# Closing phase reworked: division folded into the exponent, residual sum accumulated in PSUM by identity matmuls, and layer norm read from PSUM

A Trainium2 kernel in raw Bass, reviewed for correctness before it was run.

## The reference

~~~python
import numpy as np
import jax
import jax.numpy as jnp
def _softmax(x, axis=-1):
    return jax.nn.softmax(x, axis=axis)
def _gelu(x):
    return jax.nn.gelu(x, approximate=True)
def _silu(x):
    return jax.nn.silu(x)
def _sigmoid(x):
    return jax.nn.sigmoid(x)
def _layernorm(x, axis=-1, eps=1e-05):
    m = jnp.mean(x, axis=axis, keepdims=True)
    v = jnp.var(x, axis=axis, keepdims=True)
    return (x - m) / jnp.sqrt(v + eps)
def _scatter_add(tgt, idx, src, axis=0):
    return tgt.at[idx].add(src)
def _segment_sum(src, seg, n):
    return jax.ops.segment_sum(src, seg, n)
kernel_name = 'mk_gnn_resnorm_d1_gnn_r8_8cd8c2'
def setup_inputs(seed: int=0):
    np.random.seed(seed)
    _w = jnp.asarray
    def _rec_inputs():
        import jax
        import jax.numpy as jnp
        _gk = jax.random.key(seed)
        x = -0.000202 + 1 * jax.random.normal(jax.random.fold_in(_gk, 1), (6250, 128), jnp.float32)
        _s = jax.random.randint(jax.random.fold_in(_gk, 2), (100000,), 0, 6250, jnp.int32)
        _d = jax.random.randint(jax.random.fold_in(_gk, 3), (100000,), 0, 6250, jnp.int32)
        _loop = jnp.arange(6250, dtype=jnp.int32)
        src = jnp.concatenate([_s, _d, _loop])
        dst = jnp.concatenate([_d, _s, _loop])
        _o = jnp.argsort(dst, stable=True)
        src = src[_o]
        dst = dst[_o]
        edge_attr_128 = -6.47781e-05 + 0.999943 * jax.random.normal(jax.random.fold_in(_gk, 11), (206250, 128), jnp.float32)
        return (x, src, dst, edge_attr_128)
    x, src, dst, edge_attr_128 = _rec_inputs()
    def _L0_gnn_setup():
        import jax, jax.numpy as jnp
        import numpy as np
        N_NODES = 6250
        N_EDGES = 200000
        F = 128
        UNITS = 128
        def leaky_relu2(x):
            return jnp.where(x > 0, x, 0.2 * x)
        def glorot(key, shape):
            lim = np.sqrt(6.0 / (shape[0] + shape[1]))
            return jax.random.uniform(key, shape, jnp.float32, -lim, lim)
        key = jax.random.key(seed)
        ks = jax.random.split(key, 8)
        node = jax.random.normal(ks[0], (N_NODES, F), jnp.float32)
        edge = jax.random.normal(ks[1], (N_EDGES, F), jnp.float32)
        edge_index = jax.random.randint(ks[2], (N_EDGES, 2), 0, N_NODES, jnp.int64)
        W_lin = glorot(ks[3], (F, UNITS))
        b_lin = jnp.zeros((UNITS,), jnp.float32)
        W_att = glorot(ks[4], (2 * F, UNITS))
        b_att = jnp.zeros((UNITS,), jnp.float32)
        w_alpha = glorot(ks[5], (UNITS, 1))
        return {'node': node, 'edge': edge, 'edge_index': edge_index, 'W_lin': W_lin, 'b_lin': b_lin, 'W_att': W_att, 'b_att': b_att, 'w_alpha': w_alpha}
    _L0_gnn_all = _L0_gnn_setup()
    _L0_gnn_in = {k: v for k, v in _L0_gnn_all.items() if k in ('W_lin', 'b_lin', 'W_att', 'b_att', 'w_alpha')}
    del _L0_gnn_all
    return {'x': x, 'src': src, 'dst': dst, 'edge_attr_128': edge_attr_128, 'L0_gnn_W_lin': _L0_gnn_in['W_lin'], 'L0_gnn_b_lin': _L0_gnn_in['b_lin'], 'L0_gnn_W_att': _L0_gnn_in['W_att'], 'L0_gnn_b_att': _L0_gnn_in['b_att'], 'L0_gnn_w_alpha': _L0_gnn_in['w_alpha']}
def reference(x, src, dst, edge_attr_128, L0_gnn_W_lin, L0_gnn_b_lin, L0_gnn_W_att, L0_gnn_b_att, L0_gnn_w_alpha):
    import jax
    import jax.numpy as jnp
    def _L0_gnn_ref(node, edge, edge_index, W_lin, b_lin, W_att, b_att, w_alpha):
        import jax, jax.numpy as jnp
        import numpy as np
        N_NODES = 6250
        N_EDGES = 200000
        F = 128
        UNITS = 128
        def leaky_relu2(x):
            return jnp.where(x > 0, x, 0.2 * x)
        def glorot(key, shape):
            lim = np.sqrt(6.0 / (shape[0] + shape[1]))
            return jax.random.uniform(key, shape, jnp.float32, -lim, lim)
        recv = edge_index[:, 0]
        send = edge_index[:, 1]
        n_in = node[recv]
        n_out = node[send]
        wn_out = n_out @ W_lin + b_lin
        e_ij = leaky_relu2(jnp.concatenate([n_in, n_out], axis=-1) @ W_att + b_att)
        a_ij = (e_ij @ w_alpha)[:, 0]
        seg_max = jax.ops.segment_max(a_ij, recv, num_segments=N_NODES)
        seg_max = jnp.where(jnp.isfinite(seg_max), seg_max, 0.0)
        a_exp = jnp.exp(a_ij - seg_max[recv])
        denom = jax.ops.segment_sum(a_exp, recv, num_segments=N_NODES)
        alpha = a_exp / jnp.maximum(denom[recv], 1e-12)
        n_i = jax.ops.segment_sum(alpha[:, None] * wn_out, recv, num_segments=N_NODES)
        return jax.nn.elu(n_i)
    edge_index_t = jnp.stack([src, dst], axis=1)
    x = _layernorm(x + _L0_gnn_ref(x, edge_attr_128, edge_index_t, L0_gnn_W_lin, L0_gnn_b_lin, L0_gnn_W_att, L0_gnn_b_att, L0_gnn_w_alpha), axis=-1)
    return x
_drawn_inputs = setup_inputs
def setup_inputs(seed=0):
    import zlib
    import numpy as np
    out = dict(_drawn_inputs(seed))
    spreads = {'L0_gnn_b_lin': (0.0, 0.1), 'L0_gnn_b_att': (0.0, 0.8)}
    factors = {}
    for name, (base, spread) in spreads.items():
        noise = np.random.default_rng([zlib.crc32(name.encode()), seed]).standard_normal(out[name].shape)
        drawn = base * np.exp(spread * noise) if base else spread * noise
        out[name] = jnp.asarray(drawn.astype(out[name].dtype))
    for name, factor in factors.items():
        out[name] = (out[name] * factor).astype(out[name].dtype)
    return out
~~~

## The kernel before

This version passed the check below.

Parts that the change does not touch are left out, as marked.

~~~python
from contextlib import ExitStack
import concourse.bass as bass
from concourse import mybir
F32 = mybir.dt.float32
BF16 = mybir.dt.bfloat16
I32 = mybir.dt.int32
ALU = mybir.AluOpType
ACT = mybir.ActivationFunctionType
AX_X = mybir.AxisListType.X
P = 128
BIG = float(2.0 ** 100)
LOW = float(2.0 ** 90)
EPS = 1e-5
SLOPE = 0.2
def gnn_kernel(nc, x, src, dst, w_lin, b_lin, w_att, b_att, w_alpha, out):
    N, F = x.shape
    E = src.shape[0]
    NB = -(-N // P)
    TAIL = N - (NB - 1) * P
    C = 4
    CHUNK = C * P
    PER = 4
    UNIT = P
    U = 8
    R = 2 * F
    PLACE = R + 1
    W = 512
    PIECE = W // 2
    LOCAL = W.bit_length() - 1
    PHASES = LOCAL + P.bit_length() - 1
    UNIT_BITS = UNIT.bit_length() - 1
    PAD_PLACES = NB * (UNIT - 1)
    PROWS = -(-PAD_PLACES // W)
    PC = PROWS * W // P
    PAD_ROW = NB * P
    SENDER_BITS = 13
    BLOCK_BITS = SENDER_BITS + UNIT_BITS
    MARK = 1 << 30
    OPEN = 3
    SETS = OPEN + 1
    WINDOWS = W * P // UNIT
    HALVES = 2
    LEFT = HALVES * (NB - 1)
    KEPT = WINDOWS - LEFT
    NO = KEPT // PER
    LEFT_ROWS = LEFT * UNIT // W
    FULL_ROWS = P - LEFT_ROWS
    FROM = [0] + [W * P + n * FULL_ROWS * W for n in range(OPEN)]
    E_L = E - FROM[OPEN]
    ROWS_L, REST_L = E_L // W, E_L % W
    LEFT_AT = [None] + [FULL_ROWS] * (OPEN - 1) + [ROWS_L + 1]
    PADS_FROM = LEFT_AT[OPEN] + LEFT_ROWS
    NL = -(-((E_L + LEFT * UNIT + PAD_PLACES) // UNIT) // PER)
    NCHS = [NO] * OPEN + [NL]
    BEGIN = [NO * s for s in range(SETS)]
    NCH = sum(NCHS)
    EACH_LEFT = LEFT * UNIT // P
# ... lines 58 to 77 left out
    PAD_AT = ends_in[0]
    SORTED = [(starts_in[runs_of(s) - 1] + stages_of(s, runs_of(s) - 1)) % 2 for s in range(SETS)]
    PREPARING = 3
    COUNTING = 11
    PADDING = 10
    GAP = 1
    LANE_RING = 4
    ROWS_EACH = 8
    ROW_CHUNKS = -(-UNIT // ROWS_EACH)
    RING_S = 2
    COUNTS_S = 4
# ... lines 89 to 97 left out
    SORT_FROM, SORTED_AT = [None, 1], [None]
# ... lines 99 to 114 left out
    blocks_at = {at + 1: s for at, s in senders_at.items()}
    EMPTY_AT = SORTED_AT[OPEN - 1] + 3
    PADS_AT = SORT_FROM[OPEN] + PREPARING + COUNTING + LOCAL * (LOCAL - 1) // 4 + PADDING - 1
    TOTALS_AT = SORT_FROM[OPEN] + PREPARING + COUNTING + 1
    RAW_AT, LAST_AT, COUNT_AT = 12, 20, 23
    entry_at = {BEGIN[s] + 2: s for s in range(OPEN)}
    absent_at = {BEGIN[s] + 4: s for s in range(OPEN)}
    carry_at = {BEGIN[s] + 6: s for s in range(OPEN)}
    GROUPS = PER
    GROUP = KEPT // GROUPS
    boundary_at = {BEGIN[s + 1] - 3: s for s in range(OPEN)}
    group_at = {BEGIN[s] + NO // GROUPS * (g + 1) + 1: (s, g) for s in range(OPEN) for g in range(GROUPS - 1)}
    X_LESS_AT = 100
    single_no = {k: n for n, k in enumerate(range(ROW_CHUNKS - 1, NCH, ROW_CHUNKS))}
    single_of = {n: k for k, n in single_no.items()}
    units_by_pool = {k: [c for c in range(C) if c < C - 1 or k not in single_no] for k in range(NCH)}
    come = [0] * NCH
    for k in range(NCH):
        come[k] = (come[k - U] if k >= U else 0) + 16 * len(units_by_pool[k])
    assert all(at + U + 2 < BEGIN[s] for at, s in senders_at.items())
    assert all(at < BEGIN[s + 1] - 4 for at, s in group_at.items() for s in [s[0]])
    aside_no = {}
    for name in (("rows", 0), ("order", 0), ("cols", 0)):
        aside_no[name] = len(aside_no) + 1
    for k in range(NCH):
# ... lines 140 to 147 left out
    QUADS = -(-NB // 4)
    PAIRS = -(-NB // 2)
    TABLE_BEFORE = [0, 1, 2, 3, 4, 5, 6, 7, 8]
    TABLE_BEHIND = {1: [9, 10], 3: [11, 12], 5: [13, 14], 6: [15], 7: [16, 17], 8: [18, 19], 9: [20, 21], 10: [22, 23]}
    TABLE_LAST = [24]
    table = nc.dram_tensor("qv_table", [(NB + 1) * P, R], F32, kind="Internal").ap()
    flat_table = table.rearrange("n r -> (n r)")
    pads_dram = nc.dram_tensor("pads", [P, PC], F32, kind="Internal").ap()
    sorted_dram = [nc.dram_tensor(f"windows{s}", [WINDOWS, UNIT], F32, kind="Internal").ap() for s in range(OPEN)]
    lanes_dram = [nc.dram_tensor(f"lane_list{s}", [P * W], BF16, kind="Internal").ap() for s in range(SETS)]
    with ExitStack() as ctx:
        def sb(name, shape, dt):
            return ctx.enter_context(nc.sbuf_tensor(name, shape, dt))
        def psum(name, shape, dt):
            return ctx.enter_context(nc.psum_tensor(name, shape, dt))
        def sem(name):
            return ctx.enter_context(nc.semaphore(name))
# ... lines 165 to 261 left out
        stats = spare[:, 0:6 * NB].rearrange("p (b s) -> p b s", s=6)
        moments = spare[:, 6 * NB:8 * NB].rearrange("p (b s) -> p b s", s=2)
        early = rows[:].rearrange("p u c r -> p (u c r)")
        qv_out = early[:, 0:4 * R].rearrange("p (s n r) -> p s n r", s=2, r=R)
        xT = early[:, 4 * R:4 * R + 8 * P].rearrange("p (s c) -> p s c", s=2)
        elu_work = early[:, 0:NB * F].rearrange("p (b f) -> p b f", f=F)
        turned_ps = psum("turned_ps", [P, 4 * CHUNK], F32)
        aside = turned_ps[:, 0:CHUNK]
        weights_ps = turned_ps[:, CHUNK:2 * CHUNK]
        unit_sums_ps = turned_ps[:, 2 * CHUNK:4 * CHUNK].rearrange("p (i c) -> p i c", i=PER)[:, :, 0:F + 1]
        hidden_ps = psum("hidden_ps", [P, 2, CHUNK], F32)
        masked_ps = psum("masked_ps", [P, 2, CHUNK], F32)
        pair_ps = [hidden_ps[:], turned_ps[:, 2 * CHUNK:4 * CHUNK].rearrange("p (n c) -> p n c", n=2)]
        chosen = leaky[:].rearrange("p r e -> p (r e)").bitcast(BF16).rearrange("p (c n) -> p c n", c=PER)
        sender_ints = sloped[:, 0, :].bitcast(I32)
        sender_parts = sloped[:, 1, :].bitcast(BF16).rearrange("p (h n) -> p h n", h=2)
        rows_i = rows_of[:].bitcast(I32)
        kept_i = kept[:].bitcast(I32)
        onehotT_b = onehotT[:].bitcast(BF16).rearrange("p r (e h) -> p r e h", h=2)[:, :, :, 1]
        columns_i = columns[:].bitcast(I32)
        senders_of = senders[:].rearrange("q s (c n) -> q s n c", n=P)
        fresh_at = fresh[:].rearrange("p (u t) -> p u t", t=2)
        new_peaks_at = peaks[:, 2:].rearrange("p (u t) -> p u t", t=2)
        lows_at = lows[:].rearrange("p (u t) -> p u t", t=2)
        filled = sem("filled")
# ... lines 287 to 352 left out
        leaky_ready = sem("leaky_ready")
        masked_done = sem("masked_done")
        unit_low_ready = sem("unit_low_ready")
        new_low_ready = sem("new_low_ready")
        growth_ready = sem("growth_ready")
        weightsT_ready = sem("weightsT_ready")
        weights_done = sem("weights_done")
        weights_ready = sem("weights_ready")
        shrink_ready = sem("shrink_ready")
        low_sums_done = sem("low_sums_done")
        high_sums_done = sem("high_sums_done")
        sums_ready = sem("sums_ready")
        x_less = sem("x_less")
        finish = sem("finish")
        sqrt_done = sem("sqrt_done")
        divided = sem("divided")
        exp_done = sem("exp_done")
        mixed = sem("mixed")
        measured = sem("measured")
        spread = sem("spread")
        normed_a = sem("normed_a")
        normed_v = sem("normed_v")
        stored = sem("stored")
        SLICES = 7
        BY = NB // SLICES
        LEAD = 2
        FILLS = 9
        X_STEP = 4
        assert SLICES * BY == NB
        BATCHES = [(0, 3), (3, 5), (5, 6), (6, 7)]
        LAST_V = 4
        assert BATCHES[-1][1] * BY == NB
        def blocks_of(engine, k, times=1):
            word = nc.values_load_multi_w_load_instructions(
                packed[:, k:k + 1],
                engines=(engine,), min_val=0, max_val=(1 << 30) - 1,
                skip_runtime_bounds_check_because="they are four numbers of blocks of eight bits, each below 64")[1][0]
            turn = times.bit_length() - 1
            return [nc.s_assert_within((word & 63) * times if turn > 8 * n else word >> 8 * n - turn & 63 * times,
                                       0, (NB - 1) * times,
                                       skip_runtime_bounds_check_because="they are numbers of blocks, below NB")
                    for n in range(PER)]
        def rows_at_unit(k, c):
            if c == C - 1 and k in single_no:
                return single_rows[:, single_no[k] % RING_S, :]
            return rows[:, k % U, c, :]
        def fetched_in(n):
            return fetched[n % COUNTS_S], (n // COUNTS_S + 1) * UNIT * 16
        def place(k):
            s = min(k // NO, OPEN)
            return s, k - BEGIN[s]
        block = ctx.enter_context(nc.Block())
        @block.sync
        def _(sp):
            def load_edges(s):
                whole = FULL_ROWS if 0 < s < OPEN else P if s == 0 else ROWS_L
                for side, a in enumerate((src, dst)):
                    sp.dma_start(keys_i[0:whole, side, :],
                                 a[FROM[s]:FROM[s] + whole * W].rearrange("(p c) -> p c", c=W)).then_inc(edges_in[s], 16)
                    if s == OPEN:
                        sp.dma_start(keys_i[ROWS_L:ROWS_L + 1, side, 0:REST_L],
                                     a[E - REST_L:E].rearrange("(p c) -> p c", p=1)).then_inc(edges_in[s], 16)
            load_edges(0)
            sp.wait_ge(filled, 2)
            sp.dma_start(x_sb[:, 0:NB - 1, :],
                         x[0:(NB - 1) * P, :].rearrange("(b p) f -> p b f", p=P)).then_inc(x_in, 16)
            sp.dma_start(x_sb[0:TAIL, NB - 1, :], x[(NB - 1) * P:N, :]).then_inc(x_in, 16)
            for g in range(PAIRS):
                n = min(2, NB - 2 * g)
# ... lines 422 to 426 left out
            def read_kept(s):
                sp.wait_ge(scattered, 64 * (s + 1))
                sp.dma_start(kept[0:NO, :], sorted_dram[s][0:KEPT, :].rearrange("(n c) e -> n (c e)", c=PER)).then_inc(kept_in[s], 16)
                sp.dma_start(firsts[0:GROUP, 0, :].bitcast(F32),
                             sorted_dram[s][0:KEPT, 0:1].rearrange("(g m) e -> m (g e)", m=GROUP), allow_slow_non_contiguous=True).then_inc(firsts_in[s], 16)
                following = sorted_dram[s][1:KEPT + 1, 0:1].rearrange("(g m) e -> m (g e)", m=GROUP)
                sp.dma_start(firsts[0:GROUP - 1, 1, :].bitcast(F32), following[0:GROUP - 1, :],
                             allow_slow_non_contiguous=True).then_inc(firsts_in[s], 16)
                sp.dma_start(firsts[GROUP - 1:GROUP, 1, 0:GROUPS - 1].bitcast(F32),
                             following[GROUP - 1:GROUP, 0:GROUPS - 1], allow_slow_non_contiguous=True).then_inc(firsts_in[s], 16)
            def store_lanes(s):
                sp.wait_ge(lanes_ready, s + 1)
# ... lines 439 to 584 left out
        def _(act):
# ... lines 586 to 635 left out
            def rows_out(s):
# ... lines 637 to 639 left out
                else:
                    act.wait_ge(turned, 2 * (runs_of(0) - 1) + 1)
                    a.activation(rows_of[:], weights_ps, ACT.Copy).then_inc(aside_out, 1)
            def columns_out(s):
                aside_copy(("cols", s), columns[:].rearrange("p (c n) -> p c n", n=P)[:, :, 0:NO],
# ... lines 645 to 648 left out
            def stage_p(k):
                s, n = place(k)
                if n == 0:
                    act.wait_ge(blk_packed, 4 * (s + 1))
                of = blocks_of(mybir.EngineType.Activation, k, F)
                if k >= 2:
                    act.wait_ge(hidden_done, k - 1)
                for c in range(C):
                    last = a.activation(p_unit[:, k % 2, c * F:(c + 1) * F], p_all[:, bass.ds(of[c], F)], ACT.Copy)
                last.then_inc(p_staged, 1)
            def slope(k):
                act.wait_ge(hidden_done, k + 1)
                if k >= 2:
                    act.wait_ge(leaky_ready, k - 1)
                a.activation(sloped[:, k % 2, :], hidden_ps[:, k % 2, :], ACT.Copy, scale=SLOPE).then_inc(sloped_ready, 1)
            def weigh(k):
                if k >= 2:
                    act.wait_ge(weights_done, k - 1)
                act.wait_ge(new_low_ready, k + 1)
                at = place(k)[1] * 2 * PER + 2
                for n in range(PER):
                    unit = slice(n * UNIT, (n + 1) * UNIT)
                    last = a.activation(weightsT[:, k % 2, unit], masked_ps[:, k % 2, unit], ACT.Exp,
                                        bias=peaks[:, at + 2 * n:at + 2 * n + 1])
                last.then_inc(weightsT_ready, 1)
            def lessen(k):
                act.wait_ge(growth_ready, k + 1)
                if k >= 4:
                    act.wait_ge(sums_ready, (k - 3) * PER)
                a.activation(shrink[:, k % 4, :], growth[:, k % 4, :], ACT.Exp, scale=-1.0).then_inc(shrink_ready, 1)
            def copy_weights(k):
                act.wait_ge(weights_done, k + 1)
                if k >= 2:
                    act.wait_ge(high_sums_done, k - 1)
                a.activation(weights[:, k % 2, :], weights_ps, ACT.Copy).then_inc(weights_ready, 1)
            act.wait_ge(p_ready, PAIRS)
            for k in range(2):
                stage_p(k)
# ... lines 687 to 706 left out
            def besides(k):
                if k in turn_at:
                    s, run = turn_at[k]
                    act.wait_ge(aside_ps, aside_no["turn", (s, run)])
                    piece_out(s, run, aside, keys[:, 1 - ends_in[run], :]).then_inc(aside_out, 1)
                if k in rows_at:
# ... lines 713 to 720 left out
                    group_out(*group_at[k])
                if k in boundary_at:
                    s = boundary_at[k]
                    group_out(s, GROUPS - 1)
                    aside_copy(("lows", s), lows_T[:], aside[0:NB, 0:P])
                    aside_copy(("old", s), lows_at[:, 0:NCHS[s + 1] * PER, 0], aside[:, 0:NCHS[s + 1] * PER])
                if COUNT_AT <= k < COUNT_AT + NB:
                    b = k - COUNT_AT
                    act.wait_ge(signed, b + 1)
                    act.wait_ge(raw_ready, 3)
                    a.activation(counting[:], last_blocks[:], ACT.Sign, bias=thresholds[:, b + 1:b + 2],
                                 accum_out=signs[:, b + 1:b + 2]).then_inc(signed, 1)
                b = (k - X_LESS_AT) * X_STEP
                if 0 <= b < NB:
                    at = slice(b, min(b + X_STEP, NB))
                    a.activation(x_sb[:, at, :], x_sb[:, at, :], ACT.Copy, bias=-1.0).then_inc(x_less, 1)
            def group_out(s, g):
                aside_copy(("group", (s, g)), peaks_T[0:GROUP, g, :], aside[0:GROUP, 0:P])
            for k in range(NCH):
                step(k)
            for g in range(SLICES):
                at = slice(g * BY, (g + 1) * BY)
                act.wait_ge(divided, g + 1)
                a.activation(elu_work[:, at, :], sums[:, at, 0:F], ACT.Exp).then_inc(exp_done, 1)
            for n, (first, end) in enumerate(BATCHES):
                at = slice(first * BY, end * BY)
                act.wait_ge(spread, 3 * n + 1)
                a.activation(recip[:, at], recip[:, at], ACT.Sqrt).then_inc(sqrt_done, 1)
                act.wait_ge(spread, 3 * n + 3)
                for b in range(first * BY, min(end * BY, NB - LAST_V)):
                    a.activation(x_sb[:, b, :], x_sb[:, b, :], ACT.Identity, scale=recip[:, b:b + 1],
                                 bias=offset[:, b:b + 1]).then_inc(normed_a, 1)
        @block.tensor
        def _(pe):
            t = nc.tensor
            pe.wait_ge(consts, 6)
            pe.wait_ge(filled, FILLS)
            pe.wait_ge(weights_in, 11 * 16)
            pe.wait_ge(bias_split, 7)
            pe.wait_ge(x_in, 32)
            def turn_x(q):
                if q >= 2:
                    pe.wait_ge(xT_ready, q - 1)
                for n in range(min(4, NB - 4 * q)):
                    mm = t.transpose(masked_ps[:, q % 2, n * P:(n + 1) * P], x_sb[:, 4 * q + n, :], identf[:])
                mm.then_inc(xT_ps, 1)
            def project(g):
                pe.wait_ge(xT_ready, g // 2 + 1)
# ... lines 769 to 771 left out
                for n in range(min(2, NB - 2 * g)):
# ... lines 773 to 775 left out
                    mm = t.matmul(whole, onesb[:], bias_parts[:], start=False, stop=True, skip_group_check=True)
                mm.then_inc(pqv_ps, 1)
            def table_pair(g):
                if g % 2 == 0 and g // 2 + 1 < QUADS:
# ... lines 780 to 786 left out
            for run in range(runs_of(0) - 1):
                for h in (0, 1):
# ... lines 789 to 791 left out
                    for at in range(0, PIECE, P):
                        mm = t.transpose(turned_ps[:, h * CHUNK + at:h * CHUNK + at + P],
                                         keys[:, ends_in[run], h * PIECE + at:h * PIECE + at + P], identf[:])
                    mm.then_inc(turned, 1)
                for g in TABLE_BEHIND.get(run, []):
                    table_pair(g)
            def aside_free(name):
                pe.wait_ge(aside_out, aside_no[name] - 1)
            def turn_rows(s):
# ... lines 801 to 804 left out
                for c in range(C):
                    mm = t.transpose(aside[:, c * P:(c + 1) * P], keys[:, SORTED[s], c * P:(c + 1) * P], identf[:])
                mm.then_inc(aside_ps, 1)
                if s == 0:
                    for c in range(C):
                        mm = t.transpose(weights_ps[:, c * P:(c + 1) * P], keys[:, SORTED[s], c * P:(c + 1) * P], identf[:])
                    mm.then_inc(turned, 1)
            def spread_ranks(s):
                pe.wait_ge(windowed, 7 * s + 7)
                aside_free(("order", s))
                t.matmul(aside, onesf[:], ranks[:], start=True, stop=True).then_inc(aside_ps, 1)
            def turn_kept(s):
                pe.wait_ge(kept_in[s], 16)
                aside_free(("cols", s))
                for c in range(C):
                    mm = t.transpose(aside[:, c * P:c * P + NO], kept[0:NO, c * P:(c + 1) * P], identf[0:NO, 0:NO])
                mm.then_inc(aside_ps, 1)
            def choose_senders():
                pe.wait_ge(aside_out, aside_no["rows", 0])
                pe.wait_ge(parts_made, 5)
                for c in range(PER):
                    pe.wait_ge(chosen_ready, c + 1)
                    for h in (0, 1):
                        mm = t.matmul(weights_ps[:, 0:KEPT], sender_parts[:, h, c * UNIT:(c + 1) * UNIT], chosen[:, c, 0:KEPT],
                                      start=(c == 0 and h == 0), stop=(c == PER - 1 and h == 1))
                mm.then_inc(chosen_ps, 1)
            turn_rows(0)
            spread_ranks(0)
# ... lines 833 to 852 left out
            def mask(k):
# ... lines 854 to 857 left out
                t.matmul(whole, other[:], onehotT_b[:, k % 4, :], start=True, stop=False)
                t.matmul(whole, w_cols[:], leaky[:, k % 2, :], start=False, stop=True).then_inc(masked_done, 1)
            def turn_weights(k):
                pe.wait_ge(weightsT_ready, k + 1)
                if k >= 1:
                    pe.wait_ge(weights_ready, k)
                for c in range(C):
                    mm = t.transpose(weights_ps[:, c * P:(c + 1) * P], weightsT[:, k % 2, c * P:(c + 1) * P], identf[:])
                mm.then_inc(weights_done, 1)
            def unit_sums(k, first, end, done):
                pe.wait_ge(weights_ready, k + 1)
                if k >= 1:
                    pe.wait_ge(sums_ready, (k - 1) * PER + end)
                for c in range(first, end):
                    mm = t.matmul(unit_sums_ps[:, c, :], weights[:, k % 2, c * P:(c + 1) * P],
                                  rows_at_unit(k, c)[:, F:PLACE], start=True, stop=True)
                mm.then_inc(done, 1)
            def low_sums(k):
                unit_sums(k, 0, PER // 2, low_sums_done)
# ... lines 877 to 900 left out
            def besides(k):
                if k in turn_at:
# ... lines 903 to 907 left out
                    for c in range(C):
                        mm = t.transpose(aside[:, c * P:(c + 1) * P], keys[:, ends_in[run], c * P:(c + 1) * P], identf[:])
                    mm.then_inc(aside_ps, 1)
                if k in rows_at:
                    turn_rows(rows_at[k])
# ... lines 913 to 916 left out
                if k == TOTALS_AT:
                    pe.wait_ge(counted, 2 + 2 * 10 + 1)
                    aside_free(("totals", OPEN))
                    t.matmul(aside[:, 0:NB + 1], onesf[:], all_signs[:], start=True, stop=True).then_inc(aside_ps, 1)
                if k in absent_at:
                    s = absent_at[k]
                    pe.wait_ge(lasts_ready, s + 1)
                    aside_free(("absent", s))
                    for g in range(GROUPS):
                        mm = t.matmul(aside[0:NB, 0:1], last_of[0:GROUP, g, :], onesf[0:GROUP, 0:1],
                                      start=(g == 0), stop=(g == GROUPS - 1))
                    mm.then_inc(aside_ps, 1)
                if k in group_at:
                    turn_peaks(*group_at[k])
                if k in boundary_at:
# ... lines 932 to 935 left out
                    for g in range(GROUPS):
                        t.matmul(aside[0:NB, 0:P], last_of[0:GROUP, g, :], peaks_T[0:GROUP, g, :], start=(g == 0), stop=False)
                    t.matmul(aside[0:NB, 0:P], carry[:], lows_T[:], start=False, stop=True).then_inc(aside_ps, 1)
                    pe.wait_ge(unit_block_ready, s + 1)
                    aside_free(("old", s))
                    units = NCHS[s + 1] * PER
                    t.matmul(aside[:, 0:units], lows_T[:], unit_block[:, 0:units], start=True, stop=True).then_inc(aside_ps, 1)
            def turn_peaks(s, g):
                pe.wait_ge(new_low_ready, BEGIN[s] + NO // GROUPS * (g + 1))
                aside_free(("group", (s, g)))
                t.transpose(aside[0:GROUP, 0:P], new_peaks_at[:, g * GROUP:(g + 1) * GROUP, 0], identf[:]).then_inc(aside_ps, 1)
            for k in range(NCH):
                step(k)
        @block.vector
        def _(dve):
            v = nc.vector
            v.memset(bias_f[:], 0.0).then_inc(filled, 1)
            v.memset(x_sb[:, NB - 1, :], 0.0).then_inc(filled, 1)
            v.memset(identf[:], 0.0).then_inc(filled, 1)
            v.memset(other[:], -BIG).then_inc(filled, 1)
            v.memset(onesf[:], 1.0).then_inc(filled, 1)
            v.memset(onesb[:], 1.0).then_inc(filled, 1)
            v.memset(pad_rows[:], 0.0).then_inc(filled, 1)
            v.memset(single_rows[:, :, R:PLACE], 1.0).then_inc(filled, 1)
            v.memset(peaks[:, 0:1], 0.5 * BIG).then_inc(filled, 1)
            dve.wait_ge(consts, 4)
            v.tensor_copy(part_f[:], part_i[:]).then_inc(consts_v, 1)
            v.tensor_copy(window_no[:], window_i[:]).then_inc(consts_v, 1)
            v.tensor_scalar(thresholds[:], block_i[:], -1.0, 0.5, ALU.mult, ALU.add).then_inc(consts_v, 1)
            v.tensor_scalar(bit_i[:], part_i[:], 1, None, ALU.bitwise_and).then_inc(consts_v, 1)
            v.tensor_copy(block_f[:], block_i[:]).then_inc(consts_v, 1)
            v.memset(signs[:, 0:1], float(W)).then_inc(signed, 1)
            dve.wait_ge(consts_v, 4)
            v.tensor_scalar(row_sign[:], bit_i[:], -2.0, 1.0, ALU.mult, ALU.add).then_inc(consts_v, 1)
            v.tensor_scalar(pad_row_bit[:], pad_i[:], LOCAL, 1, ALU.arith_shift_right, ALU.bitwise_and).then_inc(pad_steps, 1)
            v.tensor_scalar(pad_col[:], pad_i[:], W - 1, None, ALU.bitwise_and).then_inc(pad_steps, 1)
            dve.wait_ge(pad_steps, 2)
            v.tensor_scalar(pad_up[:], pad_col[:], -2.0, float(W - 1), ALU.mult, ALU.add).then_inc(pad_steps, 1)
            v.tensor_scalar(pad_turn[:], pad_row_bit[:], -1.0, 1.0, ALU.mult, ALU.add).then_inc(pad_steps, 1)
            v.tensor_scalar(pad_sign[:], pad_row_bit[:], 2.0, -1.0, ALU.mult, ALU.add).then_inc(pad_steps, 1)
            dve.wait_ge(pad_steps, 5)
            v.tensor_tensor(pad_up[:], pad_up[:], pad_turn[:], ALU.mult).then_inc(pad_steps, 1)
            dve.wait_ge(pad_steps, 6)
            v.tensor_tensor(pad_up[:], pad_up[:], pad_i[:], ALU.add).then_inc(pad_steps, 1)
            dve.wait_ge(pad_steps, 7)
            v.tensor_copy(pad_col[:], pad_up[:]).then_inc(pad_steps, 1)
# ... lines 982 to 988 left out
            def pack_keys(s, packing):
                first, second = keys_i[packing, 0, :], keys_i[packing, 1, :]
                v.tensor_scalar(first, first, SENDER_BITS, MARK, ALU.logical_shift_left, ALU.bitwise_or).then_inc(prepared[s], 1)
                dve.wait_ge(prepared[s], 1)
                v.tensor_tensor(first, first, second, ALU.bitwise_or).then_inc(prepared[s], 1)
            def sign_rows(s):
                dve.wait_ge(prepared[s], 2)
                v.tensor_scalar(keys[:, 0, :], keys[:, 0, :], row_sign[:], None, ALU.mult).then_inc(prepared[s], 1)
            def make_pad_rows():
                dve.wait_ge(weights_in, 11 * 16)
                dve.wait_ge(filled, FILLS)
                v.tensor_scalar(pad_rows[:, 0:F], w_row[:], 0.0, -2.0 * LOW, ALU.is_gt, ALU.mult).then_inc(pad_rows_ready, 1)
                dve.wait_ge(pad_rows_ready, 1)
                v.tensor_scalar(pad_rows[:, 0:F], pad_rows[:, 0:F], LOW, None, ALU.add).then_inc(pad_rows_ready, 2)
                v.tensor_scalar(w_cols[:], onesf[:], w_col[:], None, ALU.mult).then_inc(w_cols_ready, 1)
            def compare(src, dst, dist):
                ins, outs = [x.rearrange("p (m t d) -> p m t d", t=2, d=dist) for x in (src, dst)]
# ... lines 1006 to 1013 left out
            def find_windows(s):
                n = 7 * s
                dve.wait_ge(aside_ps if s == 0 else aside_out, aside_no["rows", s])
                windows = (aside if s == 0 else rows_of[:]).rearrange("p (c e) -> p c e", c=PER)
                v.tensor_reduce(limits[:, 0, :], windows, AX_X, ALU.max).then_inc(windowed, 1)
                v.tensor_reduce(limits[:, 1, :], windows, AX_X, ALU.min).then_inc(windowed, 1)
                dve.wait_ge(windowed, n + 2)
                v.tensor_scalar(limit_blocks[:], limits[:].bitcast(I32), BLOCK_BITS, 63, ALU.arith_shift_right,
# ... lines 1022 to 1025 left out
                v.scalar_tensor_tensor(out=rank_block[:], in0=mixed_up[:], scalar=64.0, in1=limit_blocks[:, 0, :],
                                       op0=ALU.mult, op1=ALU.max).then_inc(windowed, 1)
                dve.wait_ge(windowed, n + 5)
                v.scalar_tensor_tensor(out=rank[:], in0=rank_block[:], scalar=float(WINDOWS), in1=window_no[:],
                                       op0=ALU.mult, op1=ALU.add).then_inc(windowed, 1)
                dve.wait_ge(windowed, n + 6)
                v.tensor_tensor(ranks[:].rearrange("p (c n) -> p c n", c=PER), identf[:].unsqueeze(1).to_broadcast([P, PER, P]),
                                rank[:].unsqueeze(2).to_broadcast([P, PER, P]), ALU.mult).then_inc(windowed, 1)
            def find_places(s, half):
                dve.wait_ge(aside_ps, aside_no["order", s])
                if half:
                    dve.wait_ge(ranked, 3 * s + 2)
                for c in (0, 1) if half == 0 else (2, 3):
                    last = v.tensor_scalar(lower[:, c % 2, :], aside, rank[:, c:c + 1], None, ALU.is_lt, ALU.add,
                                           accum_out=place_f[:, c:c + 1])
                    last.then_inc(aside_out if c == PER - 1 else ranked, 1)
                if half:
                    dve.wait_ge(ranked, 3 * (s + 1))
# ... lines 1044 to 1367 left out
            def new_peaks(k):
# ... lines 1369 to 1378 left out
                v.tensor_tensor_scan(peaks[:, at + 1:at + 1 + 2 * PER], fresh[:, k * (2 * PER):(k + 1) * (2 * PER)],
                                     lows[:, at:at + 2 * PER], first, ALU.max, ALU.min).then_inc(new_low_ready, 1)
            def grow(k):
                dve.wait_ge(new_low_ready, k + 1)
# ... lines 1383 to 1387 left out
            def add_sums(k, i, of):
# ... lines 1389 to 1396 left out
                v.scalar_tensor_tensor(out=at, in0=at, scalar=shrink[:, k % 4, i:i + 1], in1=unit_sums_ps[:, i, :],
                                       op0=ALU.mult, op1=ALU.add).then_inc(sums_ready, 1)
            make_onehot(0)
            for k in range(4):
# ... lines 1401 to 1451 left out
                if k + 2 < NCH:
                    grow(k + 2)
                if k + 5 < NCH:
                    make_onehot(k + 5)
                add_sums(k, 3, of)
            for k in range(NCH):
                step(k)
            dve.wait_ge(sums_ready, NCH * PER)
            v.tensor_scalar(recip[:], sums[:, :, F], 1e-12, None, ALU.max).then_inc(finish, 1)
            dve.wait_ge(finish, 1)
            v.reciprocal(recip[:], recip[:]).then_inc(finish, 1)
            dve.wait_ge(finish, 2)
            for g in range(SLICES):
                at = slice(g * BY, (g + 1) * BY)
                n = sums[:, at, 0:F]
                v.tensor_tensor(n, n, recip[:, at].unsqueeze(2).to_broadcast([P, BY, F]), ALU.mult).then_inc(divided, 1)
            dve.wait_ge(x_less, -(-NB // X_STEP))
            for n, (first, end) in enumerate(BATCHES):
                for g in range(first, end):
                    at = slice(g * BY, (g + 1) * BY)
                    y = x_sb[:, at, :]
                    dve.wait_ge(exp_done, g + 1)
                    v.scalar_tensor_tensor(out=y, in0=elu_work[:, at, :], scalar=1.0, in1=y,
                                           op0=ALU.min, op1=ALU.add).then_inc(mixed, 1)
                    dve.wait_ge(mixed, 2 * g + 1)
                    v.scalar_tensor_tensor(out=y, in0=sums[:, at, 0:F], scalar=0.0, in1=y,
                                           op0=ALU.max, op1=ALU.add).then_inc(mixed, 1)
                    dve.wait_ge(mixed, 2 * g + 2)
                    for b in range(g * BY, (g + 1) * BY):
                        last = v.bn_stats(stats[:, b, :], x_sb[:, b, :])
                    last.then_inc(measured, 1)
                    dve.wait_ge(measured, 2 * g + 1)
                    for b in range(g * BY, (g + 1) * BY):
                        last = v.bn_aggr(moments[:, b, :], stats[:, b, :])
                    last.then_inc(measured, 1)
                at = slice(first * BY, end * BY)
                dve.wait_ge(measured, 2 * end)
                v.tensor_scalar(recip[:, at], moments[:, at, 1], EPS, None, ALU.add).then_inc(spread, 1)
                dve.wait_ge(sqrt_done, n + 1)
                v.reciprocal(recip[:, at], recip[:, at]).then_inc(spread, 1)
                dve.wait_ge(spread, 3 * n + 2)
                v.scalar_tensor_tensor(out=offset[:, at], in0=moments[:, at, 0], scalar=-1.0, in1=recip[:, at],
                                       op0=ALU.mult, op1=ALU.mult).then_inc(spread, 1)
            for b in range(NB - LAST_V, NB):
                v.tensor_scalar(x_sb[:, b, :], x_sb[:, b, :], moments[:, b, 0:1], recip[:, b:b + 1],
                                ALU.subtract, ALU.mult).then_inc(normed_v, 1)
_INS = ["x", "src", "dst", "L0_gnn_W_lin", "L0_gnn_b_lin", "L0_gnn_W_att", "L0_gnn_b_att", "L0_gnn_w_alpha"]
def kernel(**inputs):
    import numpy as _np
    import concourse.bacc as _bacc
    from concourse import mybir as _mybir
    from concourse.bass_utils import run_bass_kernel_spmd as _run
    nc = _bacc.Bacc("TRN2", target_bir_lowering=False, num_devices=1)
    arrays, args = {}, []
    for name in _INS:
        a = _np.ascontiguousarray(inputs[name])
        arrays[f"in_{name}"] = a
        args.append(nc.dram_tensor(f"in_{name}", a.shape, _mybir.dt.from_np(a.dtype), kind="ExternalInput").ap())
    shape = inputs["x"].shape
    args.append(nc.dram_tensor("out_0", shape, F32, kind="ExternalOutput").ap())
# ... lines 1512 to 1515 left out
~~~

## The change

The closing phase is shortened by moving elementwise passes off the vector engine. The scalar engine computes the exponential straight from the undivided sums with the reciprocal denominator as its scale, and the vector engine forms elu as `max(n, min(exp(n), 1) - 1)`. The tensor engine, idle by then, adds x and elu with four identity matmuls per slice into one of four two-bank PSUM places. Layer-norm statistics and the final normalisation then read PSUM directly, and the separate pass that subtracted one from x is gone.

~~~diff
--- before.py
+++ after.py
@@ -123,9 +123,8 @@
     GROUPS = PER
     GROUP = KEPT // GROUPS
     boundary_at = {BEGIN[s + 1] - 3: s for s in range(OPEN)}
     group_at = {BEGIN[s] + NO // GROUPS * (g + 1) + 1: (s, g) for s in range(OPEN) for g in range(GROUPS - 1)}
-    X_LESS_AT = 100
     single_no = {k: n for n, k in enumerate(range(ROW_CHUNKS - 1, NCH, ROW_CHUNKS))}
     single_of = {n: k for k, n in single_no.items()}
     units_by_pool = {k: [c for c in range(C) if c < C - 1 or k not in single_no] for k in range(NCH)}
     come = [0] * NCH
@@ -270,8 +269,10 @@
         weights_ps = turned_ps[:, CHUNK:2 * CHUNK]
         unit_sums_ps = turned_ps[:, 2 * CHUNK:4 * CHUNK].rearrange("p (i c) -> p i c", i=PER)[:, :, 0:F + 1]
         hidden_ps = psum("hidden_ps", [P, 2, CHUNK], F32)
         masked_ps = psum("masked_ps", [P, 2, CHUNK], F32)
+        y_places = [turned_ps[:, 0:2 * CHUNK], turned_ps[:, 2 * CHUNK:4 * CHUNK],
+                    hidden_ps[:].rearrange("p n c -> p (n c)"), masked_ps[:].rearrange("p n c -> p (n c)")]
         pair_ps = [hidden_ps[:], turned_ps[:, 2 * CHUNK:4 * CHUNK].rearrange("p (n c) -> p n c", n=2)]
         chosen = leaky[:].rearrange("p r e -> p (r e)").bitcast(BF16).rearrange("p (c n) -> p c n", c=PER)
         sender_ints = sloped[:, 0, :].bitcast(I32)
         sender_parts = sloped[:, 1, :].bitcast(BF16).rearrange("p (h n) -> p h n", h=2)
@@ -361,14 +362,14 @@
         shrink_ready = sem("shrink_ready")
         low_sums_done = sem("low_sums_done")
         high_sums_done = sem("high_sums_done")
         sums_ready = sem("sums_ready")
-        x_less = sem("x_less")
         finish = sem("finish")
         sqrt_done = sem("sqrt_done")
-        divided = sem("divided")
         exp_done = sem("exp_done")
-        mixed = sem("mixed")
+        clipped = sem("clipped")
+        elu_ready = sem("elu_ready")
+        summed = sem("summed")
         measured = sem("measured")
         spread = sem("spread")
         normed_a = sem("normed_a")
         normed_v = sem("normed_v")
@@ -376,9 +377,8 @@
         SLICES = 7
         BY = NB // SLICES
         LEAD = 2
         FILLS = 9
-        X_STEP = 4
         assert SLICES * BY == NB
         BATCHES = [(0, 3), (3, 5), (5, 6), (6, 7)]
         LAST_V = 4
         assert BATCHES[-1][1] * BY == NB
@@ -400,8 +400,10 @@
             return fetched[n % COUNTS_S], (n // COUNTS_S + 1) * UNIT * 16
         def place(k):
             s = min(k // NO, OPEN)
             return s, k - BEGIN[s]
+        def y_ps(b, n=1):
+            return y_places[b // BY % len(y_places)][:, b % BY * F:(b % BY + n) * F]
         block = ctx.enter_context(nc.Block())
         @block.sync
         def _(sp):
             def load_edges(s):
@@ -729,27 +731,24 @@
                     act.wait_ge(signed, b + 1)
                     act.wait_ge(raw_ready, 3)
                     a.activation(counting[:], last_blocks[:], ACT.Sign, bias=thresholds[:, b + 1:b + 2],
                                  accum_out=signs[:, b + 1:b + 2]).then_inc(signed, 1)
-                b = (k - X_LESS_AT) * X_STEP
-                if 0 <= b < NB:
-                    at = slice(b, min(b + X_STEP, NB))
-                    a.activation(x_sb[:, at, :], x_sb[:, at, :], ACT.Copy, bias=-1.0).then_inc(x_less, 1)
             def group_out(s, g):
                 aside_copy(("group", (s, g)), peaks_T[0:GROUP, g, :], aside[0:GROUP, 0:P])
             for k in range(NCH):
                 step(k)
+            act.wait_ge(finish, 2)
             for g in range(SLICES):
-                at = slice(g * BY, (g + 1) * BY)
-                act.wait_ge(divided, g + 1)
-                a.activation(elu_work[:, at, :], sums[:, at, 0:F], ACT.Exp).then_inc(exp_done, 1)
+                for b in range(g * BY, (g + 1) * BY):
+                    last = a.activation(elu_work[:, b, :], sums[:, b, 0:F], ACT.Exp, scale=recip[:, b:b + 1])
+                last.then_inc(exp_done, 1)
             for n, (first, end) in enumerate(BATCHES):
                 at = slice(first * BY, end * BY)
                 act.wait_ge(spread, 3 * n + 1)
                 a.activation(recip[:, at], recip[:, at], ACT.Sqrt).then_inc(sqrt_done, 1)
                 act.wait_ge(spread, 3 * n + 3)
                 for b in range(first * BY, min(end * BY, NB - LAST_V)):
-                    a.activation(x_sb[:, b, :], x_sb[:, b, :], ACT.Identity, scale=recip[:, b:b + 1],
+                    a.activation(x_sb[:, b, :], y_ps(b), ACT.Identity, scale=recip[:, b:b + 1],
                                  bias=offset[:, b:b + 1]).then_inc(normed_a, 1)
         @block.tensor
         def _(pe):
             t = nc.tensor
@@ -945,8 +944,23 @@
                 aside_free(("group", (s, g)))
                 t.transpose(aside[0:GROUP, 0:P], new_peaks_at[:, g * GROUP:(g + 1) * GROUP, 0], identf[:]).then_inc(aside_ps, 1)
             for k in range(NCH):
                 step(k)
+            def add_up(a, g, start):
+                for first, n in ((0, 4), (4, BY - 4)):
+                    b = g * BY + first
+                    mm = t.matmul(y_ps(b, n), identf[:], a[:, b:b + n, :].rearrange("p b f -> p (b f)"), start=start, stop=not start,
+                                  skip_group_check=True)
+                return mm
+            pe.wait_ge(finish, 1)
+            for g in range(len(y_places)):
+                add_up(x_sb, g, True)
+            for g in range(SLICES):
+                if g >= len(y_places):
+                    pe.wait_ge(normed_a, (g - len(y_places) + 1) * BY)
+                    add_up(x_sb, g, True)
+                pe.wait_ge(elu_ready, g + 1)
+                add_up(elu_work, g, False).then_inc(summed, 1)
         @block.vector
         def _(dve):
             v = nc.vector
             v.memset(bias_f[:], 0.0).then_inc(filled, 1)
@@ -1460,31 +1474,32 @@
             v.tensor_scalar(recip[:], sums[:, :, F], 1e-12, None, ALU.max).then_inc(finish, 1)
             dve.wait_ge(finish, 1)
             v.reciprocal(recip[:], recip[:]).then_inc(finish, 1)
             dve.wait_ge(finish, 2)
-            for g in range(SLICES):
+            def elu(g):
                 at = slice(g * BY, (g + 1) * BY)
-                n = sums[:, at, 0:F]
-                v.tensor_tensor(n, n, recip[:, at].unsqueeze(2).to_broadcast([P, BY, F]), ALU.mult).then_inc(divided, 1)
-            dve.wait_ge(x_less, -(-NB // X_STEP))
+                dve.wait_ge(exp_done, g + 1)
+                v.tensor_scalar(elu_work[:, at, :], elu_work[:, at, :], 1.0, -1.0, ALU.min, ALU.add).then_inc(clipped, 1)
+                dve.wait_ge(clipped, g + 1)
+                for b in range(g * BY, (g + 1) * BY):
+                    last = v.scalar_tensor_tensor(out=elu_work[:, b, :], in0=sums[:, b, 0:F], scalar=recip[:, b:b + 1],
+                                                  in1=elu_work[:, b, :], op0=ALU.mult, op1=ALU.max)
+                last.then_inc(elu_ready, 1)
+            def measure(g):
+                dve.wait_ge(summed, g + 1)
+                for b in range(g * BY, (g + 1) * BY):
+                    last = v.bn_stats(stats[:, b, :], y_ps(b))
+                last.then_inc(measured, 1)
+                dve.wait_ge(measured, 2 * g + 1)
+                for b in range(g * BY, (g + 1) * BY):
+                    last = v.bn_aggr(moments[:, b, :], stats[:, b, :])
+                last.then_inc(measured, 1)
+            elu(0)
             for n, (first, end) in enumerate(BATCHES):
                 for g in range(first, end):
-                    at = slice(g * BY, (g + 1) * BY)
-                    y = x_sb[:, at, :]
-                    dve.wait_ge(exp_done, g + 1)
-                    v.scalar_tensor_tensor(out=y, in0=elu_work[:, at, :], scalar=1.0, in1=y,
-                                           op0=ALU.min, op1=ALU.add).then_inc(mixed, 1)
-                    dve.wait_ge(mixed, 2 * g + 1)
-                    v.scalar_tensor_tensor(out=y, in0=sums[:, at, 0:F], scalar=0.0, in1=y,
-                                           op0=ALU.max, op1=ALU.add).then_inc(mixed, 1)
-                    dve.wait_ge(mixed, 2 * g + 2)
-                    for b in range(g * BY, (g + 1) * BY):
-                        last = v.bn_stats(stats[:, b, :], x_sb[:, b, :])
-                    last.then_inc(measured, 1)
-                    dve.wait_ge(measured, 2 * g + 1)
-                    for b in range(g * BY, (g + 1) * BY):
-                        last = v.bn_aggr(moments[:, b, :], stats[:, b, :])
-                    last.then_inc(measured, 1)
+                    if g + 1 < SLICES:
+                        elu(g + 1)
+                    measure(g)
                 at = slice(first * BY, end * BY)
                 dve.wait_ge(measured, 2 * end)
                 v.tensor_scalar(recip[:, at], moments[:, at, 1], EPS, None, ALU.add).then_inc(spread, 1)
                 dve.wait_ge(sqrt_done, n + 1)
@@ -1492,9 +1507,9 @@
                 dve.wait_ge(spread, 3 * n + 2)
                 v.scalar_tensor_tensor(out=offset[:, at], in0=moments[:, at, 0], scalar=-1.0, in1=recip[:, at],
                                        op0=ALU.mult, op1=ALU.mult).then_inc(spread, 1)
             for b in range(NB - LAST_V, NB):
-                v.tensor_scalar(x_sb[:, b, :], x_sb[:, b, :], moments[:, b, 0:1], recip[:, b:b + 1],
+                v.tensor_scalar(x_sb[:, b, :], y_ps(b), moments[:, b, 0:1], recip[:, b:b + 1],
                                 ALU.subtract, ALU.mult).then_inc(normed_v, 1)
 _INS = ["x", "src", "dst", "L0_gnn_W_lin", "L0_gnn_b_lin", "L0_gnn_W_att", "L0_gnn_b_att", "L0_gnn_w_alpha"]
 def kernel(**inputs):
     import numpy as _np
~~~

## The check

The check is the build for the chip, then a run in the instruction-level simulator with its race detector on. The run must end, and the outputs must be finite and agree with the reference within bounds. The ways it can end:

A. it passes
B. a data race: two accesses to the same memory (SBUF, PSUM or DRAM) that nothing orders, a PSUM bank conflict among them
C. a semaphore race: a wait that different increments can meet, or an increment or clear that is not ordered with a wait and can change what the wait sees
D. deadlock or hang: instructions wait on each other for ever, whether the build finds the cycle, the simulator stops, or the run times out
E. NaN or inf turns up in an output or on the way
F. wrong values: finite, but they differ from the reference by more than the check allows
G. a read of memory that was never written or still holds another tile's data, or an access out of bounds
H. the build refuses the kernel: no space, an operand or instruction that the hardware rules do not allow, or a check of the builder such as low-precision accumulation
I. the chip stops the program with an error

## The review, before the run

**Sizes.** NB = 49, BY = 7, F = 128. Each of the four `y_places` is 1024 fp32, that is two banks, and together they fill PSUM. `add_up` splits a slice into 512 columns (b%7 = 0..3) and 384 columns (b%7 = 4..6), so no matmul crosses a bank. Only one accumulation group is open per bank: `start=True` for x, `start=False` for elu. Safe.

**First PSUM writes.** The tensor engine waits `finish` >= 1, which follows `dve.wait_ge(sums_ready, NCH * PER)`. Through `high_sums_done` and `weights_ready` that covers the earlier reads of `hidden_ps`, `masked_ps`, `weights_ps` and `aside`. Safe.

**`elu_work` over `rows`.** The scalar engine waits `finish` >= 2, after every read of `rows`. The chain `exp_done`, `clipped`, `elu_ready` orders Exp, the in-place clip, the in-place max and the matmul, with one increment per slice against `g + 1`. Safe.

**`recip` reuse.** It holds 1/denominator, then variance, for the same columns. A batch overwrites only its own columns, after `measured` >= 2*end. That follows `summed`, `elu_ready` and `exp_done` for those slices. The lookahead `elu(g + 1)` reads columns not yet overwritten. Safe.

**`x_sb`.** The tensor engine reads it for slice g before `summed` g+1. The normalised write comes after `spread`. Safe.

**Place reuse and deadlock.** Slices 4, 5 and 6 reuse places 0, 1 and 2 and wait `normed_a` >= 7, 14 and 21. Batch 0 normalises slices 0..2, which gives 21 increments. It needs only `summed` 1..3, and those need elu(0..2). `measure(3)` needs `summed` 4, which needs elu(3), issued before `measure(2)`. `measure(4)` needs elu(5) first, and elu(5) depends only on `exp_done`. No cycle.

**Numerics.** `max(n, min(exp(n), 1) - 1)` is elu for both signs. The identity matmul now mixes partitions, so a NaN in a padding row would spread. The last x block is memset to zero before its load. Nodes without edges give 0 * 1e12 = 0, exp = 1, elu = 0. Finite.

**Bank sharing between ScalarE and VectorE.** This deserves the least trust. Both now read y from PSUM, where before they read SBUF.
- During batches 0..2, VectorE measures slices in other places than the ones ScalarE normalises. Batch 0 uses places 0 to 2 while `measure(3)` uses place 3, and place 0 is measured again only after `normed_a` >= 7. Batch 1 uses places 3 and 0 against place 1, and batch 2 uses place 1 against place 2. Clean.
- The final batch is slice 6, place 2 (`hidden_ps`). ScalarE takes `range(first * BY, min(end * BY, NB - LAST_V))`, which is blocks 42, 43 and 44. VectorE takes `range(NB - LAST_V, NB)`, which is 45..48.
- Block 45 has b%7 = 3, columns 384..511. That is the same 512-column bank as blocks 42..44 (columns 0..383). Blocks 46..48 lie in the next bank.
- After the last `offset` instruction raises `spread` to 12, ScalarE is released into block 42. VectorE goes straight to `v.tensor_scalar(x_sb[:, b, :], y_ps(b), ...` with b = 45. There is no wait on `normed_a` in front of it, and ScalarE does not wait on `normed_v`. The two reads hit one bank and all quadrants at about the same time.

The Trainium skill's page "PSUM — Partial Sum Buffer" says that two engines on one bank and quadrant collide even when both only read and even at disjoint columns. Nothing in the code orders this pair. The split `LAST_V = 4` was harmless over `x_sb`, but it does not match the 4 + 3 bank split of a slice. With `LAST_V = 3`, the two engines would use different banks.

Earlier code appears to avoid the same pairing. For s == 0 `turn_rows` transposes the same keys twice, into `aside` for VectorE and into `weights_ps` for ScalarE, which are separate banks.

The remaining doubt is whether the detector counts two reads as a bank conflict.

A 0.22, B 0.68, C 0.01, D 0.02, E 0.01, F 0.02, G 0.01, H 0.02, I 0.01

Forecast: B

## The result

The version failed with a data race.

~~~text
PsumBankConflict: PSUM bank conflict (core 0): Activation READ(hidden_ps) and the earlier DVE READ(hidden_ps) both use PSUM bank 4, partitions 0-31, and nothing orders them: the earlier instruction is DVE instruction #5235 and engine Activation is only synchronized with DVE instructions through #5234. Two engines may not access one 2048-byte PSUM bank within the same 32-partition quadrant at the same time, reads included and whether or not their bytes overlap (here partitions 0-127 on DVE and 0-127 on Activation): the bank is one single-ported RAM per partition and the hardware does not arbitrate. On trn2 the NEFF runs to completion and NRT reports TRAINIUM_NC_ERROR_TYPE_PSUM_COLLISION (NRT_EXEC_COMPLETED_WITH_ERR, code 1004), a colliding read can return corrupted data and a colliding Activation or DVE write is mostly dropped; measured for every pairing of a PE write, an Activation read or write and a DVE read or write in one block, clean across quadrants and across banks. Order the two with a semaphore wait, or put them on different banks. (neuron-cc's scheduler fences such pairs, in a pass concourse does not run; Tile serializes the accesses to each PSUM bank.)
Prior Instruction I-89628 : DVE TensorScalarPtr out=[dt.float32@x_sb_set+5760:[[6272, 128], [1, 128]]] in=[dt.float32@hidden_ps_set+384:[[1024, 128], [1, 128]], dt.float32@spare_set+384:[[2048, 128], [1, 1]], dt.float32@recip_set+45:[[49, 128], [1, 1]]] op0=AluOpType.subtract reverse0=False op1=AluOpType.mult reverse1=False apply_transpose=False is_tensor_scalar_addr=False is_scalar_tensor_tensor=False is_tensor_tensor_scan=False negate_second_output=False  update:S[normed_v]++1
Current Instruction I-46685 : ACT Activation wait:S[spread]>=12 out=[dt.float32@x_sb_set+5376:[[6272, 128], [1, 128]]] in=[dt.float32@hidden_ps_set:[[1024, 128], [1, 128]], dt.float32@offset_set+42:[[49, 128], [1, 1]], dt.float32@recip_set+42:[[49, 128], [1, 1]], 0] func=ActivationFunctionType.Identity  update:S[normed_a]++1
~~~

## The repair

A later version passed the same check. Against the failing version:

~~~diff
--- before.py
+++ after.py
@@ -374,19 +374,19 @@
         normed_a = sem("normed_a")
         normed_v = sem("normed_v")
         stored = sem("stored")
         SLICES = 7
         BY = NB // SLICES
         LEAD = 2
         FILLS = 9
         assert SLICES * BY == NB
         BATCHES = [(0, 3), (3, 5), (5, 6), (6, 7)]
-        LAST_V = 4
+        LAST_V = 3
         assert BATCHES[-1][1] * BY == NB
         def blocks_of(engine, k, times=1):
             word = nc.values_load_multi_w_load_instructions(
                 packed[:, k:k + 1],
                 engines=(engine,), min_val=0, max_val=(1 << 30) - 1,
                 skip_runtime_bounds_check_because="they are four numbers of blocks of eight bits, each below 64")[1][0]
             turn = times.bit_length() - 1
             return [nc.s_assert_within((word & 63) * times if turn > 8 * n else word >> 8 * n - turn & 63 * times,
                                        0, (NB - 1) * times,
~~~

## Why

**Where the last slice lives.** `y_ps(b)` picks `y_places[b // BY % len(y_places)]`. With BY = 7 and four places, blocks 42 to 48 form slice 6, and 6 % 4 = 2, so they sit in `hidden_ps`. Each block is 128 fp32 columns and a bank holds 512. Blocks 42 to 45 therefore fill the first bank of `hidden_ps`, and blocks 46 to 48 lie in the second. `turned_ps` takes four banks, which agrees with the message calling the first bank of `hidden_ps` bank 4.

**Who reads it.** The last batch is `(6, 7)`. The scalar engine normalises `range(first * BY, min(end * BY, NB - LAST_V))`, which with LAST_V = 4 is 42, 43 and 44. The vector engine normalises `range(NB - LAST_V, NB)`, which is 45 to 48. Block 45 starts at column 3 * 128 = 384, inside the bank that also holds 42 to 44. The split cuts a bank in two.

**What orders them.** Both sides follow the last `offset` instruction, which raises `spread` to 12. The scalar engine's `act.wait_ge(spread, 3 * n + 3)` with n = 3 waits for exactly that value. The vector engine then issues `v.tensor_scalar(x_sb[:, b, :], y_ps(b), ...` for block 45 without waiting on `normed_a`, and the scalar engine never waits on `normed_v`. The two reads are siblings of one event, with no order between them.

**The message agrees number by number.**
- The vector instruction writes `x_sb_set+5760`, and 5760 / 128 = 45. It reads `hidden_ps_set+384` and `recip_set+45`.
- The scalar instruction writes `x_sb_set+5376`, and 5376 / 128 = 42. It reads `hidden_ps_set` from its start, with `wait:S[spread]>=12`.
- The scalar engine is synchronised with the vector engine through #5234, and the conflicting read is #5235. That fits #5234 being the `offset` instruction that gives `spread` its last increment.

**Why the change brought it in.** Before the change both engines read `x_sb[:, b, :]`, which is SBUF, and each touched its own blocks. Any value of LAST_V kept them apart. The change moved both inputs to `y_ps(b)` and left the split as it was. In PSUM the unit that must not be shared without an order is the bank and quadrant, and the bytes do not matter.

**The repair.** The only changed line is `LAST_V = 3`. The scalar engine now takes 42 to 45, all of the first bank, and the vector engine takes 46 to 48, all in the second. After the last `offset` instruction no bank is read by both engines, so these reads need no wait between them. This removes the shared access itself and does not merely quiet the checker, and the repaired version passed. No other line was altered, so the matmul pieces, the place reuse waits on `normed_a` and the elu chain needed nothing.

A wait in front of the vector engine's loop for the scalar engine's last `normed_a` should also order the pair, at the cost of running the two engines one after the other (not run).

**Not settled.** The message names only one pair. Whether the reads of blocks 43 and 44 would be reported too is not shown, though the same argument covers them. The message reports missing order. It does not show how far the two reads would overlap in time on hardware.

## On a chip

Yes, whenever the two reads overlap in time: the Trainium skill's page "PSUM — Partial Sum Buffer" reports that a ScalarE read against a VectorE read in one bank and quadrant raised the collision error in every measured execute, disjoint columns included, with colliding reads mostly returning wrong data. The run would end with status 1004, and blocks 42 to 45 of the output could be corrupted. The scalar engine is released by the vector instruction issued just before the read of block 45, so overlap is likely, but this kernel was not run on a chip.

## The review in hindsight

The forecast was right, and so was the cause. The deciding step was to put numbers on the final batch: "Block 45 has b%7 = 3, columns 384..511. That is the same 512-column bank as blocks 42..44", followed by the observation that neither engine waits for the other after `spread` reaches 12. The tool named that very pair, and the review's suggested `LAST_V = 3` is the repair that passed.

The review also checked the earlier batches place by place and called them clean, which the passing repair bears out.

Its closing doubt, "whether the detector counts two reads as a bank conflict", kept 0.22 on a pass. The page it had just cited counts reads against reads as collisions, so that doubt rested only on how the checker was built.

## What to carry to other kernels

When a change moves an operand from SBUF to PSUM, redo every split of work between engines in units of bank and 32-partition quadrant. A split by block that was safe over disjoint SBUF bytes can cut a bank in half. Reads count: two engines that only read one bank in the same quadrant still need an order, or else different banks or quadrants. Look especially at an engine that raises a semaphore and goes straight on, against the engine which that semaphore releases: the wait orders the released engine after that event, but not against what the raising engine issues next.
